# Transformer decoder layer: causal attention, MLP, masked cross-attention, mixture of experts

A Trainium2 kernel in raw Bass, and a series of changes to it. Each change is traced through the code, then its result is given.

The kernel runs three phases over 32 batch rows: causal self-attention with a gated MLP in groups of four rows, masked cross-attention row by row, and a mixture of six routed experts plus one shared expert. Each engine has its own instruction stream, and counting semaphores order the streams. In cross-attention the sync engine's DMAs stack high and low parts of queries and keys into `qst` and `kst`, with row `ROWS` carrying the negated row maximum, so that one matmul yields shifted scores. The tensor engine works in 12 slots per row: it masks and scores into three PSUM banks, the scalar engine takes exponentials into the `pr` buffers, and `weighted_values` accumulates them into bank 6. The vector engine finds maxima for the next row, and the three phases reuse the same SBUF space.

## The inputs

The reference program's inputs, by name, type and shape:

~~~text
x: float32 [32, 112, 256]
ctx_1024: float32 [32, 375, 256]
mask_BxSxS2_ik1: int32 [32, 112, 375]
L0_attn_norm1_w: float32 [256]
L0_attn_Wq: float32 [256, 256]
L0_attn_Wk: float32 [256, 256]
L0_attn_Wv: float32 [256, 256]
L0_attn_beta_w: float32 [256, 1]
L0_attn_beta_b: float32 [1]
L0_attn_Wo: float32 [256, 256]
L0_attn_alpha_logit: float32 [256]
L0_attn_norm2_w: float32 [256]
L0_attn_w_gate: float32 [256, 512]
L0_attn_w_up: float32 [256, 512]
L0_attn_w_down: float32 [512, 256]
L0_xattn_wq: float32 [256, 256]
L0_xattn_wk: float32 [256, 256]
L0_xattn_wv: float32 [256, 256]
L0_xattn_w_out: float32 [256, 256]
L0_ffn_gate_w: float32 [6, 256]
L0_ffn_gate_b: float32 [6]
L0_ffn_ew1: float32 [6, 256, 256]
L0_ffn_ew2: float32 [6, 256, 256]
L0_ffn_ew3: float32 [6, 256, 256]
L0_ffn_fc1: float32 [256, 256]
L0_ffn_fc2: float32 [256, 256]
L0_ffn_fc3: float32 [256, 256]
~~~

## The kernel

This version passes the check below. Parts that the changes do not touch are left out, as marked.

~~~python
from contextlib import ExitStack
import numpy as np
import concourse.bass as bass
from concourse import mybir
ALU = mybir.AluOpType
ACT = mybir.ActivationFunctionType
F32 = mybir.dt.float32
F32R = mybir.dt.float32r
BF16 = mybir.dt.bfloat16
I32 = mybir.dt.int32
AX = mybir.AxisListType.X
P = 128
B, T, D = 32, 112, 256
S2 = 375
HEADS, HD = 16, 16
FF = 512
NE, EW = 6, 256
GB = 4
G = B // GB
GT = GB * T
DC = D // P
FC = FF // P
KC = 3
KP = S2 // KC
S2E = S2 + 1
HPG = DC * (NE + 1)
FRONT = 4
LEVELS = (2, 4, 8, 16, 32, 64)
SLOTS = KC * HEADS // 4
PROBS = 4
BIG = float(2 ** 40)
PAIRS = HEADS // 2
PPC = PAIRS // DC
ROWS = 3 * 2 * HD
STAGES = 4
RB = 3
ROUNDS = (B - 3) // RB
DENSE = (3, 7)
HPB = 4
LN_EPS, RMS_EPS = 1e-5, 1e-6
M_SUNEG, M_LE, M_B1, M_BT = 0, 1, 2, 3
N_MASKS = 4 + len(LEVELS)
def shape_constants():
    t = np.arange(T)
    row, col = t[:, None], t[None, :]
    masks = np.zeros((T, N_MASKS, T), np.float32)
    masks[:, M_SUNEG] = np.where(col > row, -1.0, 0.0)
    masks[:, M_LE] = row <= col
# ... lines 49 to 56 left out
def decoder_layer(nc, io, out):
    with ExitStack() as ctx:
        def sb_in(scope):
            return lambda name, shape, dt=F32: scope.enter_context(nc.sbuf_tensor(name, shape, dt))
        def sem(name):
            return ctx.enter_context(nc.semaphore(name))
        sb = sb_in(ctx)
        psum = ctx.enter_context(nc.psum_tensor("psum", [P, 8, 512], F32))
# ... lines 65 to 120 left out
        with ExitStack() as scope:
            w2 = sb_in(scope)
            for name in ("xk", "xv"):
                wparts[name] = tuple(w2(f"w{name}_{part}", [P, DC, D], F32R) for part in ("hi", "lo"))
            ctxT = w2("ctxT", [P, DC, S2])
            chi = w2("chi", [P, DC, S2E], F32R)
            clo = w2("clo", [P, DC, S2E], F32R)
            maskq = w2("maskq", [T, S2], I32)
            maskk = w2("maskk", [KP, KC, T], I32)
            biasq = w2("biasq", [T, RB, S2])
            flagk = w2("flagk", [KP, RB, KC, T], BF16)
            negbig = w2("negbig", [KP, KP], BF16)
            h2 = w2("h2", [T, D])
            h2T = w2("h2T", [P, DC, T])
            qhi = w2("qhi", [P, DC, T], F32R)
            qlo = w2("qlo", [P, DC, T], F32R)
            khi = w2("khi", [P, DC, S2E], F32R)
            klo = w2("klo", [P, DC, S2E], F32R)
            smax = w2("smax", [T, PPC, DC, 2])
            junk = w2("junk", [T, 2, S2])
            w2("gap_a", [HEADS, S2E])
            negm = w2("negm", [HEADS, T], F32R)
            qst, kst, vaug = {}, {}, {}
            for i in (0, 2, 1):
                qst[i] = w2(f"qst{i}", [ROWS + 1, PPC, DC, 2, T], F32R)
                kst[i] = w2(f"kst{i}", [ROWS + 1, PPC, DC, S2E], F32R)
                w2(f"gap_k{i}", [P, PPC, DC, S2E])
                vaug[i] = w2(f"vaug{i}", [KP, KC, HEADS, 2 * HD])
            pr = [w2(f"pr{i}", [KP, HPB, T]) for i in range(PROBS)]
            pv = w2("pv", [P, HPB * T])
            rden = w2("rden", [T, HEADS, 1])
            on = w2("on", [T, HEADS, HD])
            onT = w2("onT", [P, DC, T])
        with ExitStack() as scope:
            w3 = sb_in(scope)
            h3 = w3("h3", [T, GB, D])
            h3hi = w3("h3hi", [P, DC, GT], F32R)
            h3lo = w3("h3lo", [P, DC, GT], F32R)
            ehi = [w3("ehi0", [P, NE + 1, DC, EW], F32R)]
            sg3 = w3("sg3", [P, 2, GT])
            rhi = w3("rhi", [P, DC, NE], F32R)
            rlo = w3("rlo", [P, DC, NE], F32R)
            ehi += [w3(f"ehi{i}", [P, NE + 1, DC, EW], F32R) for i in (1, 2)]
            elo = [w3(f"elo{i}", [P, NE + 1, DC, EW], F32R) for i in range(3)]
# ... lines 165 to 174 left out
        names = """x_in0 x_in w_in2 router_in c_in c_in2 masks_in setup_pool setup_act setup_dve alpha_t alpha_d w_hi w_lo
            bn1 var1 rs1 xn1 h1 blog ht_ps ht_hi ht_lo q_ps k_ps v_ps q_sb va_sb v_scan tanh_b ksq kscale_a root_b kscale_b kscale_c kscale
            kt_sb kT_ps vt_ps kT_sb vt_sb gram_ps aq_ps negs cmask tri0a tri0 aT_sb
            xps xsb tps_t tps_tt tri_up triT_up y_ps y_sb oT_ps oT_hi oT_lo wo_ps x1_sb x1_sq rms_a rms x_plus h2_sb h2t_ps h2t_hi h2t_lo
            g_ps u_ps silu hid hid_hi hid_lo down_ps x_mlp""".split()
        s = {n: sem(n) for n in names + [f"stage{i}" for i in range(STAGES)]}
        s2 = {n: sem("c_" + n) for n in """cleared ctx_in c_hi c_lo mask_in ready bn flags stat rs h hT_ps hT_sb q_ps q_hi q_lo k_ps k_hi k_lo v01_ps v_ps v_sb qst0 qst1 qst2 kst0 kst1 kst2
            max_ps smax mt_ps negm negm_in sc_ps exp pv_done pv_sb ot_ps rden on onT_ps onT_sb wo_ps x_new""".split()}
        s3 = {n: sem("e_" + n) for n in """bn stat rs h ht_ps ht_hi ht_lo lg_ps logit ex prob cmp rank sel wsum gate g_ps u_ps silu hid hid_hi hid_lo d_ps x_new x_out r_hi r_lo w_hi w_lo""".split()}
        block = ctx.enter_context(nc.Block())
        def cols(j, width=T):
            return slice(j * width, (j + 1) * width)
        def pair(stack, n):
            return stack[:, n % PPC, n // PPC]
        def head(stack, hd):
            return pair(stack, hd // 2)[:, hd % 2]
        def down_bank(e):
            return 0 if e < NE else 6
        def ht3_banks(g):
            return 4 if isinstance(g, int) and g == 0 else 2
        def max_bank(row, hd):
            return (2, 6)[hd % 2] if is_row(row, 0) else 4 + hd % 2
        def over_rows(mask):
            return masks[:, mask, :].unsqueeze(1).broadcast_to([T, GB, T])
        def wait_apart(eng, semaphore, value):
            eng.wait_ge(semaphore, value)
            eng.sem_inc(apart[eng.engine], 1)
        def ahead(t, par, rows):
            return t + (par + rows) // RB, (par + rows) % RB
        def filled(stack, t):
            return {"kst": 48, "qst": 96}[stack] * (t + 1)
        def split_weights():
            pieces = []
# ... lines 208 to 219 left out
        PIECES = len(pieces)
        READY = {"v": 3, "o": 4, "down": PIECES - 2, "xk": PIECES - 1, "xv": PIECES}
        def mlp_bank(m, alone):
            return 0 if alone and m % 2 == 0 else 4
        def is_row(b, row):
            return isinstance(b, int) and b == row
        @block.sync
        def _(sp):
            def load_x(g, done):
                sp.dma_start(x[:, g * GB:(g + 1) * GB, :], io["x"][g * GB:(g + 1) * GB].rearrange("b t d -> t b d")).then_inc(s[done], 16)
            def load_piece(k):
                if k >= STAGES:
                    sp.wait_ge(s["w_lo"], k - STAGES + 1)
                sp.dma_start(stage[:, k % STAGES], pieces[k][0]).then_inc(s[f"stage{k % STAGES}"], 16)
            load_x(0, "x_in0")
            for k in range(STAGES):
                load_piece(k)
            for tile, name in ((keep, "keep"), (masks, "masks")):
                sp.dma_start(tile[:], io[name]).then_inc(s["masks_in"], 16)
            for g in range(1, G):
                load_x(g, "x_in")
            for k in range(STAGES, PIECES):
                load_piece(k)
            for tile, name in ((xwq, "xwq"), (xwo, "xwo")):
                sp.dma_start(tile[:], io[name].rearrange("(c p) n -> p c n", p=P)).then_inc(s["w_in2"], 16)
            sp.dma_start(router[:], io["router"].rearrange("(c p) n -> p c n", p=P)).then_inc(s["router_in"], 16)
            def load_expert(k):
                n = PIECES + k
                if n - STAGES < PIECES:
                    sp.wait_ge(s["w_lo"], n - STAGES + 1)
                else:
                    sp.wait_ge(s3["w_lo"], k - STAGES + 1)
                sp.dma_start(stage[:, n % STAGES], io[("e1", "e3", "e2")[k % 3]][k // 3].rearrange("(c p) n -> p c n", p=P)).then_inc(s[f"stage{n % STAGES}"], 16)
            sp.wait_ge(s["vt_ps"], G)
            def load_context(t, par):
                b = t * RB + par
                if not is_row(b, 0):
                    sp.wait_ge(s2["c_lo"], b)
                sp.dma_start(ctxT[:], io["ctxT"][bass.ds(b, 1)].rearrange("a (c p) k -> p (a c) k", p=P)).then_inc(s2["ctx_in"], 16)
            def load_masks(t, par):
                b = t * RB + par
                if not is_row(b, 0):
                    sp.wait_ge(s2["flags"], b)
                ready = s2["mask_in"]
                sp.dma_start(maskq[:], io["mask"][bass.ds(b, 1)].rearrange("a q k -> (a q) k")).then_inc(ready, 16)
                sp.dma_start(maskk[:], io["maskT"][bass.ds(b, 1)].rearrange("a (c p) q -> p (a c) q", p=KP)).then_inc(ready, 16)
            def spread_heads(t, par):
                b = t * RB + par
                for src, r, ready in ((khi, 0, "k_hi"), (khi, 2, "k_hi"), (klo, 1, "k_lo")):
                    sp.wait_ge(s2[ready], DC * (b + 1))
                    sp.dma_start(kst[par][cols(r, 2 * HD)].bitcast(F32), src[:].bitcast(F32)).then_inc(s2[f"kst{par}"], 16)
                for src, r, ready in ((qhi, 0, "q_hi"), (qhi, 1, "q_hi"), (qlo, 2, "q_lo")):
                    sp.wait_ge(s2[ready], b + 1)
                    for e in range(2):
                        dst = qst[par][cols(2 * r + e, HD), :, :, e]
                        sp.dma_start(dst.bitcast(F32), src[cols(e, P // 2)].bitcast(F32)).then_inc(s2[f"qst{par}"], 16)
            def spread_max(t, par):
                b = t * RB + par
                sp.wait_ge(s2["negm"], b + 1)
                sp.dma_start(qst[par][ROWS:ROWS + 1].bitcast(F32), negm[:].bitcast(F32)).then_inc(s2["negm_in"], 16)
            def step(t, par, load=True, heads=True):
                if load:
                    load_masks(*ahead(t, par, 3))
                    load_context(*ahead(t, par, 3))
                if heads:
                    spread_heads(*ahead(t, par, 2))
                spread_max(*ahead(t, par, 1))
            load_context(0, 0)
            load_masks(0, 0)
            sp.wait_ge(s2["ready"], 1)
            load_context(0, 1)
            spread_heads(0, 0)
            load_masks(0, 1)
            sp.wait_ge(s["x_mlp"], G)
            load_context(0, 2)
            load_masks(0, 2)
            spread_max(0, 0)
            sp.wait_ge(s2["ready"], 2)
            spread_heads(0, 1)
            for k in range(STAGES):
# ... lines 300 to 309 left out
            with sp.Fori(0, G) as g:
                sp.wait_ge(s3["x_new"], (g + 1) * (NE + 1))
                sp.dma_start(out[bass.ds(g * GB, GB)].rearrange("b t d -> t b d"), x[:, bass.ds(g * GB, GB), :]).then_inc(s3["x_out"], 16)
            sp.wait_ge(s3["x_out"], 16 * G)
        @block.gpsimd
        def _(pool):
# ... lines 316 to 322 left out
            def powers(g):
                pool.wait_ge(s["var1"], g + 1)
                nc.gpsimd.tensor_tensor(rs[:], rs[:], half[:, 0:1, :].broadcast_to([T, 2, GB]), op=ALU.pow).then_inc(s["rs1"], 1)
# ... lines 326 to 333 left out
            def rsqrt(t, par):
                pool.wait_ge(s2["stat"], t * RB + par + 1)
                nc.gpsimd.tensor_tensor(rs[:, 0, 0:1], rs[:, 0, 0:1], half[:, 0, 0:1], op=ALU.pow).then_inc(s2["rs"], 1)
            def clear_stack(i):
                nc.gpsimd.memset(qst[i][0:ROWS].bitcast(F32), 0.0).then_inc(s2["cleared"], 1)
                pool.wait_ge(s2["cleared"], 2 * i + 1)
                nc.gpsimd.memset(kst[i][ROWS:ROWS + 1].bitcast(F32), 1.0).then_inc(s2["cleared"], 1)
                pool.wait_ge(s2["cleared"], 2 * i + 2)
            def stack_constants():
# ... lines 343 to 345 left out
                for part in (chi, clo):
                    nc.gpsimd.memset(part[:, :, S2:S2E].bitcast(F32), 0.0)
                nc.gpsimd.tensor_scalar(negbig[:], ident[0:KP, 0:KP], -BIG, None, ALU.mult).then_inc(s2["ready"], 1)
            def step(g, mlp=True, ahead=True):
                pool.wait_ge(s["negs"], g + 1)
                for n in range(len(LEVELS)):
                    nc.gpsimd.tensor_tensor(cT[:, n], negT[:], over_rows(M_BT + 1 + n), op=ALU.mult).then_inc(s["cmask"], 1)
                    if n == 2 and ahead:
                        powers(g + 1)
                if mlp:
                    add_attention(g - 1)
                if ahead:
                    root_beta(g + 1)
                    key_scale(g + 1)
                else:
                    stack_constants()
                    rsqrt(0, 0)
                wait_apart(pool, s["x1_sq"], g + 1)
                nc.gpsimd.tensor_scalar(small[:, 5], small[:, 5], 1.0 / D, RMS_EPS, ALU.mult, ALU.add).then_inc(s["rms_a"], 1)
                pool.wait_ge(s["rms_a"], g + 1)
                nc.gpsimd.tensor_tensor(small[:, 5], small[:, 5], half[:, 0, :], op=ALU.pow).then_inc(s["rms"], 1)
            def add_attention(g):
                pool.wait_ge(s["x1_sb"], g + 1)
                nc.gpsimd.tensor_tensor(x[:, bass.ds(g * GB, GB), :], x[:, bass.ds(g * GB, GB), :], x1[:], op=ALU.add).then_inc(s["x_plus"], 1)
# ... lines 370 to 382 left out
            def mask_bias(t, par):
                b = t * RB + par
                if not isinstance(b, int) or b >= RB:
                    pool.wait_ge(s2["sc_ps"], SLOTS * (b - RB + 1))
                wait_apart(pool, s2["mask_in"], 32 * (b + 1))
                nc.gpsimd.tensor_scalar(biasq[:, par, :], maskq[:], 1.0, -BIG, ALU.is_equal, ALU.mult)
                nc.gpsimd.tensor_scalar(flagk[:, par], maskk[:], 1.0, None, ALU.is_equal).then_inc(s2["flags"], 1)
            def step(t, par, power=True):
                mask_bias(*ahead(t, par, 2))
                if power:
                    rsqrt(*ahead(t, par, 3))
# ... lines 394 to 410 left out
            def rsqrt_group(g):
                pool.wait_ge(s3["stat"], g + 1)
                nc.gpsimd.tensor_tensor(rs[:, 0, :], rs[:, 0, :], half[:, 0, :], op=ALU.pow).then_inc(s3["rs"], 1)
            rsqrt_group(0)
            for stack in ("qst1", "kst1"):
                pool.wait_ge(s2[stack], filled(stack[:3], ROUNDS + 1))
            pool.wait_ge(s["router_in"], 16)
            nc.gpsimd.tensor_copy(rhi[:], router[:]).then_inc(s3["r_hi"], 1)
            pool.wait_ge(s3["r_hi"], 1)
            nc.gpsimd.tensor_tensor(rlo[:], router[:], rhi[:].bitcast(F32), op=ALU.subtract).then_inc(s3["r_lo"], 1)
            for k in range(3 * (NE + 1)):
                n = PIECES + k
                if k == 0:
                    pool.wait_ge(s2["pv_done"], SLOTS * (B - 1) + PROBS)
                if k == 6:
                    pool.wait_ge(s2["x_new"], B)
# ... lines 427 to 433 left out
        def _(pe):
            def transpose_in(src, b0, b1, done):
                for c in range(DC):
                    for j in range(GB):
# ... lines 438 to 446 left out
            def weight_cols(name, m):
                return [tuple(w[:, c, cols(m, P)] for w in wparts[name]) for c in range(DC)]
            def token_cols(parts, j, chunks=DC):
                return [tuple(part[:, c, cols(j)] for part in parts) for c in range(chunks)]
            def chunks_of(parts, chunks=DC):
                return [tuple(part[:, c] for part in parts) for c in range(chunks)]
            def transpose_h1(g):
                pe.wait_ge(s["h1"], g + 1)
                transpose_in(h, 2, 3, s["ht_ps"])
# ... lines 456 to 466 left out
            def project_v1(g, m):
                split_products(bank[m][:, 0:GT], zip(weight_cols("v", m), chunks_of((hThi, hTlo)))).then_inc(s["v_ps"], 1)
            def transpose_h2(p):
# ... lines 470 to 474 left out
                transpose_in(h2n, 4, 5, s["h2t_ps"])
            def gate(p, m, alone=False):
                if m == 0:
                    pe.wait_ge(s["h2t_lo"], p + 1)
# ... lines 479 to 482 left out
                split_products(bank[mlp_bank(m, alone)][:, 0:GT], zip(weight_cols("gate", m), chunks_of((h2Thi, h2Tlo)))).then_inc(s["g_ps"], 1)
            def up(p, m, alone=False):
                if not alone and m > 0:
                    pe.wait_ge(s["hid"], FC * p + m)
                split_products(bank[mlp_bank(m, alone) + 1][:, 0:GT], zip(weight_cols("up", m), chunks_of((h2Thi, h2Tlo)))).then_inc(s["u_ps"], 1)
            def gate_up(p, m):
                gate(p, m, alone=True)
                up(p, m, alone=True)
# ... lines 491 to 559 left out
            def project_o(g):
# ... lines 561 to 563 left out
                mm.then_inc(s["wo_ps"], 1)
            def step(g, mlp=True, ahead=True):
                p = g - 1
                transpose_k(g)
                project_v1(g, 0)
                products_of_keys(g)
                for n in range(len(LEVELS)):
                    double(g, n, mlp)
                    if n == 0:
                        transpose_v(g)
                    if mlp and n == 1:
                        transpose_h2(p)
                    if mlp and n >= 2:
                        gate(p, n - 2)
                if mlp:
                    up(p, FC - 1)
                solve_values(g)
                if ahead:
                    transpose_h1(g + 1)
                if mlp:
                    mlp_down(p, range(GB if ahead else GB // 2))
                attend(g)
                if ahead:
                    project_k1(g + 1)
                    project_q1(g + 1)
                else:
                    mlp_down(p, range(GB // 2, GB))
                project_o(g)
# ... lines 592 to 601 left out
            pe.wait_ge(s["w_in2"], 16 * 2)
            pe.nop().then_inc(s2["pv_done"], PROBS)
            def project_k(t, par, m):
                f = t * RB + par
                if m == 0:
                    pe.wait_ge(s2["c_lo"], f + 1)
                    if not is_row(f, 0):
                        pe.wait_ge(s2["v_sb"], 2 * f)
                split_products(bank[DENSE[m]][:, 0:S2E], zip(weight_cols("xk", m), chunks_of((chi, clo)))).then_inc(s2["k_ps"], 1)
            def transpose_h(t, par):
                f = t * RB + par
# ... lines 613 to 624 left out
            def project_v(t, par, part):
# ... lines 626 to 632 left out
                for c3 in ((0, 1), (2,))[part]:
                    keys = [(chi[:, c, cols(c3, KP)], clo[:, c, cols(c3, KP)]) for c in range(DC)]
                    mm = split_products(bank[DENSE[1 - part]][0:KP, cols(c3 % 2, D)], zip(keys, chunks_of(wparts["xv"])))
                mm.then_inc(s2[("v01_ps", "v_ps")[part]], 1)
            def row_max(t, par, heads):
                n = t * RB + par
                for hd in heads:
                    if hd == 0:
                        pe.wait_ge(s2[f"qst{par}"], filled("qst", t))
                        pe.wait_ge(s2[f"kst{par}"], filled("kst", t))
                        if not is_row(n, 0):
                            pe.wait_ge(s2["negm"], n)
                    if hd >= 2:
                        pe.wait_ge(s2["smax"], HEADS * n + hd - 1)
                    pe.matmul(bank[max_bank(n, hd)][0:T, 0:S2E], head(qst[par][0:ROWS], hd), pair(kst[par][0:ROWS], hd // 2), start=True, stop=True).then_inc(s2["max_ps"], 1)
            def transpose_max(t, par):
                n = t * RB + par
                pe.wait_ge(s2["smax"], HEADS * (n + 1))
                pe.transpose(bank[5][0:HEADS, 0:T], smax[:].rearrange("q h m e -> q (h m e)"), ident[0:T, 0:T]).then_inc(s2["mt_ps"], 1)
            def mask_scores(t, par, q):
                b = t * RB + par
                if q == 0:
                    pe.wait_ge(s2["negm_in"], 16 * (b + 1))
                    pe.wait_ge(s2["flags"], b + 1)
                pe.wait_ge(s2["exp"], SLOTS * b + q + 1)
                flags = flagk[:, par, q // HPB, :].unsqueeze(1).broadcast_to([KP, HPB, T])
                pe.matmul(bank[q % 3][0:KP, 0:GT], negbig[:], flags, start=True, stop=False, skip_group_check=True)
            def score(t, par, q, i):
                n = HPB // 2 * (q % HPB) + i
                both = pair(qst[par], n).rearrange("r e q -> r (e q)")
                mm = pe.matmul(bank[q % 3][0:KP, cols(i, 2 * T)], pair(kst[par], n)[:, cols(q // HPB, KP)], both, start=False, stop=True, skip_group_check=True)
                if i == HPB // 2 - 1:
                    mm.then_inc(s2["sc_ps"], 1)
            def weighted_values(t, par, q):
                b = t * RB + par
                c3 = q // HPB
                if q == 0 and not is_row(b, 0):
                    pe.wait_ge(s2["pv_sb"], b)
                pe.wait_ge(s2["exp"], SLOTS * b + q + 4)
                for i in range(HPB):
                    hd = HPB * (q % HPB) + i
                    row = 2 * HD * i
                    mm = pe.matmul(bank[6][row:row + 2 * HD, cols(hd // HPB)], vaug[par][:, c3, hd], pr[q % PROBS][:, i],
                                   start=q == 0, stop=c3 == KC - 1, skip_group_check=True)
                mm.then_inc(s2["pv_done"], 1)
            def transpose_o(t, par):
                p = t * RB + par
                pe.wait_ge(s2["pv_sb"], p + 1)
                if isinstance(p, int) and p >= B - 3:
                    pe.wait_ge(s2["v_sb"], 2 * B)
                    pe.wait_ge(s2["x_new"], p)
                else:
                    pe.wait_ge(s2["k_lo"], DC * (p + 3) + 1)
                for g4 in range(HPB):
                    mm = pe.transpose(bank[DENSE[0]][0:T, cols(g4, P)], pv[:, cols(g4)], ident[:])
                mm.then_inc(s2["ot_ps"], 1)
# ... lines 689 to 695 left out
                p = t * RB + par
                pe.wait_ge(s2["onT_sb"], p + 1)
                for c in range(DC):
                    mm = pe.matmul(bank[DENSE[0]][0:T, 0:D], onT[:, c], xwo[:, c], start=c == 0, stop=c == DC - 1)
                mm.then_inc(s2["wo_ps"], 1)
            def step(t, par, first=False, following=2):
                prev, nxt, far = ahead(t, par, -1), ahead(t, par, 1), ahead(t, par, 2)
                for q in range(SLOTS):
                    mask_scores(t, par, q)
                    score(t, par, q, 0)
                    if following >= 1 and q < HEADS // 2:
                        row_max(*nxt, (2 * q,))
                    score(t, par, q, 1)
                    if following >= 1 and q < HEADS // 2:
                        row_max(*nxt, (2 * q + 1,))
                    if q >= 2:
                        weighted_values(t, par, q - 2)
                    elif not first:
                        weighted_values(*prev, SLOTS - 2 + q)
                    if q in (1, 2) and following >= 2 and not first:
                        project_k(*far, q - 1)
                    if q == 3 and not first:
                        transpose_o(*prev)
                    if q == 4 and following >= 2:
                        transpose_h(*far)
                    if q == 5 and not first:
                        transpose_on(*prev)
                    if q == 6 and following >= 2:
                        project_q(*far)
                    if q == 7 and not first:
                        project_out(*prev)
                    if q == 8 and following >= 1:
                        transpose_max(*nxt)
                    if q == 8 and following == 0:
                        transpose_group(0)
                    if q == 8 and following >= 2:
                        project_v(*far, 0)
                        project_v(*far, 1)
# ... lines 734 to 738 left out
            def half_expert(g, e, m, w):
                it = DC * e + m
                b0, done, left = ((4, "g_ps", "silu"), (6, "u_ps", "hid"))[w]
                if e == 0 and m == 0 and w == 0:
                    pe.wait_ge(s3["ht_lo"], g + 1)
                    pe.wait_ge(s3["r_lo"], 1)
                if m == 0:
                    pe.wait_ge(s3["w_lo"], 3 * e + w + 1)
                if it >= 2:
                    pe.wait_ge(s3[left], HPG * g + it - 1)
                elif w == 1 and m == 0 and not (isinstance(g, int) and g == 0):
                    pe.wait_ge(s3["x_new"], (NE + 1) * g)
                parts = [(wp[w][:, e, c, cols(m, P)], hp[:, c]) for wp, hp in ((ehi, h3hi), (elo, h3hi), (ehi, h3lo)) for c in range(DC)]
                for n, (wp, hp) in enumerate(parts):
                    mm = pe.matmul(bank[b0 + it % 2][:, 0:GT], wp, hp, start=n == 0, stop=n == len(parts) - 1)
                    if n == len(parts) - 1:
                        mm.then_inc(s3[done], 1)
                    if e == 0:
                        route(g, (2 * m + w) * len(parts) + n)
# ... lines 758 to 815 left out
            transpose_max(0, 0)
            project_v(0, 1, 0)
            project_v(0, 1, 1)
            project_k(0, 2, 0)
            project_k(0, 2, 1)
            pe.wait_ge(s2["ready"], 2)
            for par in range(RB):
                step(0, par, first=par == 0)
            with pe.Fori(1, ROUNDS) as t:
                for par in range(RB):
                    step(t, par)
            for par in range(RB):
                step(ROUNDS, par)
            step(ROUNDS + 1, 0, following=1)
            step(ROUNDS + 1, 1, following=0)
            for q in (SLOTS - 2, SLOTS - 1):
                weighted_values(ROUNDS + 1, 1, q)
            half_expert(0, 0, 0, 0)
            transpose_o(ROUNDS + 1, 1)
            half_expert(0, 0, 1, 0)
            transpose_on(ROUNDS + 1, 1)
            half_expert(0, 0, 0, 1)
            project_out(ROUNDS + 1, 1)
            half_expert(0, 0, 1, 1)
            experts(0, True)
            with pe.Fori(1, G - 1) as g:
                experts(g, True)
            experts(G - 1, False)
        @block.scalar
        def _(act):
            act.dma_start(ident[:], io["ident"]).then_inc(s["c_in"], 16)
            for n, name in enumerate(("L0_attn_norm1_w", "L0_attn_norm2_w", "L0_attn_alpha_logit")):
                act.dma_start(pcol[:, n, :], io[name]).then_inc(s["c_in"], 16)
# ... lines 849 to 865 left out
            def high_h2(p):
                act.wait_ge(s["h2t_ps"], p + 1)
                nc.scalar.copy(h2Thi[:], psum[:, 4:6, 0:GT]).then_inc(s["h2t_hi"], 1)
            def silu1(p, m, alone=False):
                act.wait_ge(s["g_ps"], FC * p + m + 1)
                if m >= 2:
# ... lines 872 to 903 left out
            def beta_tanh(g):
                act.wait_ge(s["blog"], GB * (g + 1))
                nc.scalar.activation(small[:, 0], blogit[:], ACT.Tanh, bias=betab[:, 1:2], scale=0.5).then_inc(s["tanh_b"], 1)
            def step(g, mlp=True, ahead=True):
                p = g - 1
                act.wait_ge(s["kT_ps"], g + 1)
                nc.scalar.copy(kT[:], psum[:, 2:4, 0:GT]).then_inc(s["kT_sb"], 1)
                if mlp:
                    squares(p)
                act.wait_ge(s["v_ps"], DC * (g + 1))
                for m in range(DC):
                    last = nc.scalar.activation(va[:, m], bank[m][:, 0:GT], ACT.Copy, scale=alpha[:, 0, m:m + 1])
                last.then_inc(s["va_sb"], 1)
                for n in range(len(LEVELS)):
                    for u in range(2):
                        act.wait_ge(s["xps"], 2 * len(LEVELS) * g + 2 * n + u + 1)
                        nc.scalar.copy(xq[:, 2 * u:2 * u + 2], bank[6 + u][0:T, 0:2 * T]).then_inc(s["xsb"], 1)
                    if n == 1:
                        scale_values(g)
                    if mlp and n == 1:
                        high_h2(p)
                    if mlp and n >= 3:
                        silu1(p, n - 3)
                        high_hidden1(p, n - 3)
                    if not mlp:
                        high_weights(READY["o"] + n)
                    if ahead and n == FC:
                        beta_tanh(g + 1)
                if mlp:
                    silu1(p, FC - 1)
                    high_hidden1(p, FC - 1)
                if not ahead:
                    for k in range(READY["down"], PIECES):
                        high_weights(k)
                act.wait_ge(s["y_ps"], g + 1)
                nc.scalar.copy(y[:].rearrange("t (u j) d -> t u (j d)", u=2), psum[0:T, 0:2, :]).then_inc(s["y_sb"], 1)
                if ahead:
                    high_h1(g + 1)
                else:
                    act.wait_ge(s2["ready"], 1)
                    high_context(0, 0)
                act.wait_ge(s["oT_ps"], g + 1)
                nc.scalar.copy(oThi[:], psum[:, 6:8, 0:GT]).then_inc(s["oT_hi"], 1)
                if ahead:
                    scale_keys(g + 1)
# ... lines 949 to 963 left out
            def high_k(t, par, m):
                f = t * RB + par
                act.wait_ge(s2["k_ps"], DC * f + m + 1)
                if m == 0 and not is_row(f, 0):
                    before = ahead(t, par, -1)
                    act.wait_ge(s2[f"kst{before[1]}"], filled("kst", before[0]))
                    act.wait_ge(s2[f"qst{before[1]}"], filled("qst", before[0]))
                nc.scalar.copy(khi[:, m], bank[DENSE[m]][:, 0:S2E]).then_inc(s2["k_hi"], 1)
            def copy_h(t, par):
                act.wait_ge(s2["hT_ps"], t * RB + par + 1)
# ... lines 974 to 977 left out
            def copy_v(t, par, part):
                act.wait_ge(s2[("v01_ps", "v_ps")[part]], t * RB + par + 1)
                if part == 0:
                    nc.scalar.copy(vaug[par][:, 0:2, :, 0:HD], bank[DENSE[1]][0:KP, :].rearrange("k (c h d) -> k c h d", c=2, d=HD)).then_inc(s2["v_sb"], 1)
                else:
                    nc.scalar.copy(vaug[par][:, 2, :, 0:HD], bank[DENSE[0]][0:KP, 0:D].rearrange("k (h d) -> k h d", d=HD)).then_inc(s2["v_sb"], 1)
            def negate_max(t, par):
                act.wait_ge(s2["mt_ps"], t * RB + par + 1)
                nc.scalar.mul(negm[:], bank[5][0:HEADS, 0:T], -1.0).then_inc(s2["negm"], 1)
            def exponentials(t, par, q):
                done = SLOTS * (t * RB + par) + q
                act.wait_ge(s2["sc_ps"], done + 1)
                act.wait_ge(s2["pv_done"], done + 1)
                nc.scalar.activation(pr[q % PROBS][:].rearrange("k i q -> k (i q)"), bank[q % 3][0:KP, 0:GT], ACT.Exp, scale=1.0 / HD ** 0.5).then_inc(s2["exp"], 1)
            def copy_pv(t, par):
                p = t * RB + par
                act.wait_ge(s2["pv_done"], SLOTS * (p + 1) + PROBS)
                nc.scalar.copy(pv[:], bank[6][:, 0:GT]).then_inc(s2["pv_sb"], 1)
            def copy_on(t, par):
# ... lines 997 to 1003 left out
            def high_expert(k):
                n = PIECES + k
                act.wait_ge(s[f"stage{n % STAGES}"], 16 * (n // STAGES + 1))
                nc.scalar.copy(ehi[k % 3][:, k // 3], stage[:, n % STAGES]).then_inc(s3["w_hi"], 1)
            def step(t, par, first=False, following=2, context=True):
                prev, nxt, far = ahead(t, par, -1), ahead(t, par, 1), ahead(t, par, 2)
                for q in range(SLOTS):
                    exponentials(t, par, q)
                    if q == 1 and not first:
                        copy_pv(*prev)
                    if q in (1, 2) and following >= 2:
                        high_k(*far, q - 1)
                    if q == 4 and following >= 2:
                        copy_h(*far)
                    if q == 5 and not first:
                        copy_on(*prev)
                    if q == 6 and following >= 2:
                        high_q(*far)
                    if q == 8 and following >= 1:
                        negate_max(*nxt)
                    if q == 8 and following >= 2:
                        copy_v(*far, 0)
                    if q == 9 and following >= 2:
                        copy_v(*far, 1)
                    if q == 9 and context:
                        high_context(*ahead(t, par, 3))
                    if q in (3, 5, 7) and following == 0:
                        high_expert((q + 3) // 2)
                    if q == 9 and following == 0:
                        high_h(0)
# ... lines 1034 to 1068 left out
            for stack in ("qst1", "kst1"):
                act.wait_ge(s2[stack], filled(stack[:3], ROUNDS + 1))
            high_expert(1)
            act.wait_ge(s2["sc_ps"], SLOTS * (B - 1))
            high_expert(2)
            step(ROUNDS + 1, 1, following=0, context=False)
            copy_pv(ROUNDS + 1, 1)
            copy_on(ROUNDS + 1, 1)
            def high_hidden(g, it):
# ... lines 1078 to 1081 left out
                nc.scalar.copy(hid3hi[:, e % 2, m], hid3[:, it % 2]).then_inc(s3["hid_hi"], 1)
            def experts(g, ahead, split=False):
                for it in range(HPG):
                    act.wait_ge(s3["g_ps"], HPG * g + it + 1)
# ... lines 1086 to 1105 left out
        def _(dve):
# ... lines 1107 to 1163 left out
            def low_h2(p):
                dve.wait_ge(s["h2t_hi"], p + 1)
                nc.vector.tensor_tensor(h2Tlo[:], psum[:, 4:6, 0:GT], h2Thi[:].bitcast(F32), op=ALU.subtract).then_inc(s["h2t_lo"], 1)
            def hidden1(p, m, alone=False):
                dve.wait_ge(s["silu"], FC * p + m + 1)
                dve.wait_ge(s["u_ps"], FC * p + m + 1)
# ... lines 1170 to 1185 left out
            def step(g, mlp=True, ahead=True):
                p = g - 1
                NL = len(LEVELS)
# ... lines 1189 to 1281 left out
            def x_row(b):
                return x[:, bass.ds(b, 1), :].rearrange("t a d -> t (a d)")
# ... lines 1284 to 1294 left out
            def low_k(t, par, m):
                dve.wait_ge(s2["k_hi"], DC * (t * RB + par) + m + 1)
                nc.vector.tensor_tensor(klo[:, m], bank[DENSE[m]][:, 0:S2E], khi[:, m].bitcast(F32), op=ALU.subtract).then_inc(s2["k_lo"], 1)
            def low_q(t, par):
                dve.wait_ge(s2["q_hi"], t * RB + par + 1)
                nc.vector.tensor_tensor(qlo[:], bank[DENSE[1]][:, 2 * T:4 * T].rearrange("p (m q) -> p m q", m=DC), qhi[:].bitcast(F32), op=ALU.subtract).then_inc(s2["q_lo"], 1)
            def maxima(t, par, heads):
                n = t * RB + par
                for hd in heads:
                    if hd == 0:
                        dve.wait_ge(s2["flags"], n + 1)
                    if hd >= 2:
                        dve.wait_ge(s2["smax"], HEADS * n + hd - 1)
                    wait_apart(dve, s2["max_ps"], HEADS * n + hd + 1)
                    nc.vector.tensor_tensor_reduce(out=junk[:, hd % 2, :], in0=bank[max_bank(n, hd)][0:T, 0:S2], in1=biasq[:, par, :], scale=1.0, scalar=-3e38,
                                                   op0=ALU.add, op1=ALU.max, accum_out=head(smax, hd).unsqueeze(1)).then_inc(s2["smax"], 1)
            def normalise_heads(t, par):
                p = t * RB + par
                dve.wait_ge(s2["ot_ps"], p + 1)
                o = bank[DENSE[0]][0:T, :].rearrange("q (h d) -> q h d", h=HEADS)
                nc.vector.reciprocal(rden[:], o[:, :, HD:HD + 1]).then_inc(s2["rden"], 1)
                dve.wait_ge(s2["rden"], p + 1)
                nc.vector.tensor_tensor(on[:], o[:, :, 0:HD], rden[:].broadcast_to([T, HEADS, HD]), op=ALU.mult).then_inc(s2["on"], 1)
            def add_row(t, par):
                p = t * RB + par
# ... lines 1320 to 1332 left out
            def low_h(g):
                dve.wait_ge(s3["ht_hi"], g + 1)
                nc.vector.tensor_tensor(h3lo[:], psum[:, ht3_banks(g):ht3_banks(g) + 2, 0:GT], h3hi[:].bitcast(F32), op=ALU.subtract).then_inc(s3["ht_lo"], 1)
            def step(t, par, first=False, following=2, norm=True):
                prev, nxt, far = ahead(t, par, -1), ahead(t, par, 1), ahead(t, par, 2)
                for q in range(SLOTS):
                    if following >= 1 and q < HEADS // 2:
                        maxima(*nxt, (2 * q, 2 * q + 1))
                    if q in (2, 3) and following >= 2:
                        low_k(*far, q - 2)
                    if q == 4 and not first:
                        normalise_heads(*prev)
                    if q == 7 and following >= 2:
                        low_q(*far)
                    if q == 7 and not first:
                        add_row(*prev)
                if norm:
                    normalise(*ahead(t, par, 3))
                    low_context(*ahead(t, par, 3))
# ... lines 1352 to 1457 left out
                        if ahead and e == FRONT:
                            normalise_group(g + 1)
                if ahead:
                    low_h(g + 1)
                accumulate(g, NE)
                dve.wait_ge(s3["x_new"], (NE + 1) * (g + 1))
            dve.wait_ge(s2["x_new"], B)
            with dve.Fori(0, G - 1) as g:
                experts(g, True)
            experts(G - 1, False)
def kernel(**inputs):
    import concourse.bacc as bacc
    from concourse.bass_utils import run_bass_kernel_spmd
    f = {n: np.ascontiguousarray(a) for n, a in inputs.items()}
    by_pair = (DC, PPC, 2, HD)
    def split_heads(w):
        return np.ascontiguousarray(w.T.reshape(D, *by_pair).transpose(0, 1, 3, 4, 2).reshape(D, D))
    arrays = {n: f[n] for n in (
        "x", "L0_attn_norm1_w", "L0_attn_Wq", "L0_attn_Wk", "L0_attn_Wv", "L0_attn_beta_b", "L0_attn_Wo",
        "L0_attn_alpha_logit", "L0_attn_norm2_w", "L0_attn_w_gate", "L0_attn_w_up", "L0_attn_w_down", "L0_ffn_gate_b")}
    arrays["beta_row"] = f["L0_attn_beta_w"].reshape(D)
    arrays["norm1_row"] = f["L0_attn_norm1_w"].reshape(D)
    for n in ("L0_attn_norm1_w", "L0_attn_norm2_w", "L0_attn_alpha_logit"):
        arrays[n] = np.ascontiguousarray(f[n].reshape(DC, P).T)
    arrays["mask"] = f["mask_BxSxS2_ik1"]
    arrays["maskT"] = np.ascontiguousarray(f["mask_BxSxS2_ik1"].transpose(0, 2, 1))
    arrays["ctxT"] = np.ascontiguousarray(f["ctx_1024"].transpose(0, 2, 1))
    arrays["xwq"] = split_heads(f["L0_xattn_wq"])
    arrays["xwk"] = split_heads(f["L0_xattn_wk"])
    arrays["xwv"] = np.ascontiguousarray(f["L0_xattn_wv"].T)
    arrays["xwo"] = np.ascontiguousarray(f["L0_xattn_w_out"].T)
    arrays["router"] = np.ascontiguousarray(f["L0_ffn_gate_w"].T)
    arrays["e1"] = np.ascontiguousarray(np.concatenate([f["L0_ffn_ew1"].transpose(0, 2, 1), f["L0_ffn_fc1"].T[None]]))
    arrays["e3"] = np.ascontiguousarray(np.concatenate([f["L0_ffn_ew3"].transpose(0, 2, 1), f["L0_ffn_fc2"].T[None]]))
    arrays["e2"] = np.ascontiguousarray(np.concatenate([f["L0_ffn_ew2"].transpose(0, 2, 1), f["L0_ffn_fc3"].T[None]]))
    arrays.update(shape_constants())
    nc = bacc.Bacc("TRN2", target_bir_lowering=False, num_devices=1)
    io = {n: nc.dram_tensor(f"in_{n}", a.shape, mybir.dt.from_np(a.dtype), kind="ExternalInput").ap() for n, a in arrays.items()}
    out = nc.dram_tensor("out", (B, T, D), F32, kind="ExternalOutput").ap()
    decoder_layer(nc, io, out)
    r = run_bass_kernel_spmd(nc, [{f"in_{n}": a for n, a in arrays.items()}], core_ids=[0])
    return r.results[0]["out"]
~~~

## The check

Each version is built for the chip and then run in the instruction-level simulator with its race detector on. The run must end, and the outputs must be finite and agree with the reference within bounds. A version can fail by a data race (a PSUM bank conflict among them), a semaphore race, a deadlock, NaN or inf, wrong values, a read of memory that it has not written, or a refusal by the build. The simulator fills memory that was never written with NaN and refuses most reads of bytes that still belong to an earlier tile.

## Change 1, to the kernel above

~~~diff
--- before.py
+++ after.py
@@ -136,13 +136,13 @@
             qlo = w2("qlo", [P, DC, T], F32R)
             khi = w2("khi", [P, DC, S2E], F32R)
             klo = w2("klo", [P, DC, S2E], F32R)
-            smax = w2("smax", [T, PPC, DC, 2])
+            smax = w2("smax", [T, 2, PPC, DC])
             junk = w2("junk", [T, 2, S2])
             w2("gap_a", [HEADS, S2E])
             negm = w2("negm", [HEADS, T], F32R)
             qst, kst, vaug = {}, {}, {}
             for i in (0, 2, 1):
-                qst[i] = w2(f"qst{i}", [ROWS + 1, PPC, DC, 2, T], F32R)
+                qst[i] = w2(f"qst{i}", [ROWS + 1, 2, PPC, DC, T], F32R)
                 kst[i] = w2(f"kst{i}", [ROWS + 1, PPC, DC, S2E], F32R)
                 w2(f"gap_k{i}", [P, PPC, DC, S2E])
                 vaug[i] = w2(f"vaug{i}", [KP, KC, HEADS, 2 * HD])
@@ -187,7 +187,9 @@
         def pair(stack, n):
             return stack[:, n % PPC, n // PPC]
         def head(stack, hd):
-            return pair(stack, hd // 2)[:, hd % 2]
+            return pair(stack[:, hd % 2], hd // 2)
+        def both(stack, n):
+            return stack[:, :, n % PPC, n // PPC]
         def down_bank(e):
             return 0 if e < NE else 6
         def ht3_banks(g):
@@ -267,11 +269,12 @@
                 b = t * RB + par
                 for src, r, ready in ((khi, 0, "k_hi"), (khi, 2, "k_hi"), (klo, 1, "k_lo")):
                     sp.wait_ge(s2[ready], DC * (b + 1))
-                    sp.dma_start(kst[par][cols(r, 2 * HD)].bitcast(F32), src[:].bitcast(F32)).then_inc(s2[f"kst{par}"], 16)
+                    dst = kst[par][r:ROWS:3]
+                    sp.dma_start(dst.bitcast(F32), src[:].bitcast(F32)).then_inc(s2[f"kst{par}"], 16)
                 for src, r, ready in ((qhi, 0, "q_hi"), (qhi, 1, "q_hi"), (qlo, 2, "q_lo")):
                     sp.wait_ge(s2[ready], b + 1)
                     for e in range(2):
-                        dst = qst[par][cols(2 * r + e, HD), :, :, e]
+                        dst = qst[par][3 * e + r:ROWS:6, e]
                         sp.dma_start(dst.bitcast(F32), src[cols(e, P // 2)].bitcast(F32)).then_inc(s2[f"qst{par}"], 16)
             def spread_max(t, par):
                 b = t * RB + par
@@ -659,8 +662,7 @@
                 pe.matmul(bank[q % 3][0:KP, 0:GT], negbig[:], flags, start=True, stop=False, skip_group_check=True)
             def score(t, par, q, i):
                 n = HPB // 2 * (q % HPB) + i
-                both = pair(qst[par], n).rearrange("r e q -> r (e q)")
-                mm = pe.matmul(bank[q % 3][0:KP, cols(i, 2 * T)], pair(kst[par], n)[:, cols(q // HPB, KP)], both, start=False, stop=True, skip_group_check=True)
+                mm = pe.matmul(bank[q % 3][0:KP, cols(i, 2 * T)], pair(kst[par], n)[:, cols(q // HPB, KP)], both(qst[par], n), start=False, stop=True, skip_group_check=True)
                 if i == HPB // 2 - 1:
                     mm.then_inc(s2["sc_ps"], 1)
             def weighted_values(t, par, q):
@@ -1470,8 +1472,8 @@
     from concourse.bass_utils import run_bass_kernel_spmd
     f = {n: np.ascontiguousarray(a) for n, a in inputs.items()}
     by_pair = (DC, PPC, 2, HD)
-    def split_heads(w):
-        return np.ascontiguousarray(w.T.reshape(D, *by_pair).transpose(0, 1, 3, 4, 2).reshape(D, D))
+    def split_heads(w, order):
+        return np.ascontiguousarray(w.T.reshape(D, *by_pair).transpose(0, 1, *order).reshape(D, D))
     arrays = {n: f[n] for n in (
         "x", "L0_attn_norm1_w", "L0_attn_Wq", "L0_attn_Wk", "L0_attn_Wv", "L0_attn_beta_b", "L0_attn_Wo",
         "L0_attn_alpha_logit", "L0_attn_norm2_w", "L0_attn_w_gate", "L0_attn_w_up", "L0_attn_w_down", "L0_ffn_gate_b")}
@@ -1482,8 +1484,8 @@
     arrays["mask"] = f["mask_BxSxS2_ik1"]
     arrays["maskT"] = np.ascontiguousarray(f["mask_BxSxS2_ik1"].transpose(0, 2, 1))
     arrays["ctxT"] = np.ascontiguousarray(f["ctx_1024"].transpose(0, 2, 1))
-    arrays["xwq"] = split_heads(f["L0_xattn_wq"])
-    arrays["xwk"] = split_heads(f["L0_xattn_wk"])
+    arrays["xwq"] = split_heads(f["L0_xattn_wq"], (3, 4, 2))
+    arrays["xwk"] = split_heads(f["L0_xattn_wk"], (4, 3, 2))
     arrays["xwv"] = np.ascontiguousarray(f["L0_xattn_wv"].T)
     arrays["xwo"] = np.ascontiguousarray(f["L0_xattn_w_out"].T)
     arrays["router"] = np.ascontiguousarray(f["L0_ffn_gate_w"].T)
~~~

The change makes the head parity the outer axis of `smax` and `qst`, interleaves the stacked rows of `qst` and `kst`, and reorders the `xwk` columns to suit. Two things are to be checked: whether `spread_heads` puts matching query and key components on the same row, and whether the flattened `smax` order agrees with the order in which `spread_max` fills `qst`.

`split_heads` views a weight column as `(DC, PPC, 2, HD)`, here (m, h, e, d). Order `(3, 4, 2)` puts the query on partition 64e + 4d + h of chunk m; order `(4, 3, 2)` puts the key on partition 8d + 4e + h. The key DMA folds 128 partitions into 32 rows of four pairs, so row index 2d + e lands on `kst` row 3(2d + e) + r. The query DMA sends component d of half e to `qst[par][3 * e + r:ROWS:6, e]`, row 6d + 3e + r. The two rows are equal for every r, and the other parity's rows keep the zeros of `clear_stack`.

`smax` is `[T, 2, PPC, DC]`, and `head` addresses it as [e, h, m]. The string `"q h m e -> q (h m e)"` only names axes and flattens them as stored, giving column 8e + 2h + m. `transpose_max` makes that the `negm` row, and `spread_max` copies 16 such rows into `qst` row 96, whose axes run e, h, m, q. `both` reads e before q at fixed h and m, the column order in which `score` filled the bank before.

Verdict: it passes the check.

Result: the version passed the check.

## Change 2, on top of change 1

~~~diff
--- before.py
+++ after.py
@@ -27,7 +27,7 @@
 FRONT = 4
 LEVELS = (2, 4, 8, 16, 32, 64)
 SLOTS = KC * HEADS // 4
-PROBS = 4
+PROBS = 6
 BIG = float(2 ** 40)
 PAIRS = HEADS // 2
 PPC = PAIRS // DC
@@ -144,9 +144,14 @@
             for i in (0, 2, 1):
                 qst[i] = w2(f"qst{i}", [ROWS + 1, 2, PPC, DC, T], F32R)
                 kst[i] = w2(f"kst{i}", [ROWS + 1, PPC, DC, S2E], F32R)
-                w2(f"gap_k{i}", [P, PPC, DC, S2E])
+                if i == 0:
+                    w2("gap_k0", [P, DC * T * 2])
+                    pr = [w2(f"pr{n}", [KP, HPB, T]) for n in range(PROBS - 4)]
+                    w2("gap_k3", [P, PPC * DC * S2E - DC * T * 2 - (PROBS - 4) * HPB * T])
+                else:
+                    w2(f"gap_k{i}", [P, PPC, DC, S2E])
                 vaug[i] = w2(f"vaug{i}", [KP, KC, HEADS, 2 * HD])
-            pr = [w2(f"pr{i}", [KP, HPB, T]) for i in range(PROBS)]
+            pr += [w2(f"pr{n}", [KP, HPB, T]) for n in range(PROBS - 4, PROBS)]
             pv = w2("pv", [P, HPB * T])
             rden = w2("rden", [T, HEADS, 1])
             on = w2("on", [T, HEADS, HD])
@@ -274,7 +279,7 @@
                 for src, r, ready in ((qhi, 0, "q_hi"), (qhi, 1, "q_hi"), (qlo, 2, "q_lo")):
                     sp.wait_ge(s2[ready], b + 1)
                     for e in range(2):
-                        dst = qst[par][3 * e + r:ROWS:6, e]
+                        dst = qst[par][cols(2 * r + e, HD), :, :, e]
                         sp.dma_start(dst.bitcast(F32), src[cols(e, P // 2)].bitcast(F32)).then_inc(s2[f"qst{par}"], 16)
             def spread_max(t, par):
                 b = t * RB + par
@@ -651,7 +656,7 @@
             def transpose_max(t, par):
                 n = t * RB + par
                 pe.wait_ge(s2["smax"], HEADS * (n + 1))
-                pe.transpose(bank[5][0:HEADS, 0:T], smax[:].rearrange("q h m e -> q (h m e)"), ident[0:T, 0:T]).then_inc(s2["mt_ps"], 1)
+                pe.transpose(bank[5][0:HEADS, 0:T], smax[:].rearrange("q e h m -> q (e h m)"), ident[0:T, 0:T]).then_inc(s2["mt_ps"], 1)
             def mask_scores(t, par, q):
                 b = t * RB + par
                 if q == 0:
@@ -710,10 +715,12 @@
                     score(t, par, q, 1)
                     if following >= 1 and q < HEADS // 2:
                         row_max(*nxt, (2 * q + 1,))
-                    if q >= 2:
-                        weighted_values(t, par, q - 2)
-                    elif not first:
-                        weighted_values(*prev, SLOTS - 2 + q)
+                    if q % HPB == 1 and q > HPB:
+                        for earlier in range(q - HPB - 1, q - 1):
+                            weighted_values(t, par, earlier)
+                    elif q == 1 and not first:
+                        for earlier in range(SLOTS - HPB, SLOTS):
+                            weighted_values(*prev, earlier)
                     if q in (1, 2) and following >= 2 and not first:
                         project_k(*far, q - 1)
                     if q == 3 and not first:
@@ -830,7 +837,7 @@
                 step(ROUNDS, par)
             step(ROUNDS + 1, 0, following=1)
             step(ROUNDS + 1, 1, following=0)
-            for q in (SLOTS - 2, SLOTS - 1):
+            for q in range(SLOTS - HPB, SLOTS):
                 weighted_values(ROUNDS + 1, 1, q)
             half_expert(0, 0, 0, 0)
             transpose_o(ROUNDS + 1, 1)
~~~

The change raises `PROBS` to six with two `pr` buffers inside the `gap_k0` space, issues `weighted_values` in groups of four, writes `qst` rows in contiguous blocks and relabels the `smax` axes. Two things are to be checked: whether each `qst` row holds the component that the same `kst` row holds, and whether the relocated `pr` buffers share no bytes with data still in use.

In the version it starts from, `xwk` columns run d, e, h, and `kst[par][r:ROWS:3]` puts key component d of parity e on row 6d + 3e + r. The query DMA now targets `qst[par][cols(2 * r + e, HD), :, :, e]`, row 32r + 16e + d. Row 1 thus holds `qhi` component 1 against `klo` component 0. In `[ROWS + 1, 2, PPC, DC, T]` the last `e` also selects the chunk instead of the parity. The 16 × 2 × 4 × 112 elements still equal 64 × 2 × 112, so the copy fits, but head 8's query lands at parity 0, pair 1, chunk 0, where `head` and `both` read head 2.

The `pr` place holds: 1,792 bytes of gap, two buffers of 1,792 and 6,656 of `gap_k3` make the former 12,032. Those bytes fall under experts 2 and 3 of `elo[0]`, and gpsimd waits for `x_new` of all rows at `k == 6`.

`row_max` and `score` multiply the same mismatched stacks, so the exponentials stay finite while the attention weights are wrong.

Verdict: it gives wrong values.

Result: the version gave wrong values.

~~~text
output 0 (32, 112, 256): relative error 5.259e-02 (under 2e-2 is asked for); farthest at (21, 36, 96): -6.136925220489502 for -2.116650104522705
~~~

## Change 3, on top of change 1

This one passes the check and is taken as given; later changes start from it.

~~~diff
--- before.py
+++ after.py
@@ -651,7 +651,7 @@
             def transpose_max(t, par):
                 n = t * RB + par
                 pe.wait_ge(s2["smax"], HEADS * (n + 1))
-                pe.transpose(bank[5][0:HEADS, 0:T], smax[:].rearrange("q h m e -> q (h m e)"), ident[0:T, 0:T]).then_inc(s2["mt_ps"], 1)
+                pe.transpose(bank[5][0:HEADS, 0:T], smax[:].rearrange("q e h m -> q (e h m)"), ident[0:T, 0:T]).then_inc(s2["mt_ps"], 1)
             def mask_scores(t, par, q):
                 b = t * RB + par
                 if q == 0:
~~~

## Change 4, on top of change 3

~~~diff
--- before.py
+++ after.py
@@ -27,7 +27,7 @@
 FRONT = 4
 LEVELS = (2, 4, 8, 16, 32, 64)
 SLOTS = KC * HEADS // 4
-PROBS = 4
+PROBS = 6
 BIG = float(2 ** 40)
 PAIRS = HEADS // 2
 PPC = PAIRS // DC
@@ -144,9 +144,14 @@
             for i in (0, 2, 1):
                 qst[i] = w2(f"qst{i}", [ROWS + 1, 2, PPC, DC, T], F32R)
                 kst[i] = w2(f"kst{i}", [ROWS + 1, PPC, DC, S2E], F32R)
-                w2(f"gap_k{i}", [P, PPC, DC, S2E])
+                if i == 0:
+                    w2("gap_k0", [P, DC * T * 2])
+                    pr = [w2(f"pr{n}", [KP, HPB, T]) for n in range(PROBS - 4)]
+                    w2("gap_k3", [P, PPC * DC * S2E - DC * T * 2 - (PROBS - 4) * HPB * T])
+                else:
+                    w2(f"gap_k{i}", [P, PPC, DC, S2E])
                 vaug[i] = w2(f"vaug{i}", [KP, KC, HEADS, 2 * HD])
-            pr = [w2(f"pr{i}", [KP, HPB, T]) for i in range(PROBS)]
+            pr += [w2(f"pr{n}", [KP, HPB, T]) for n in range(PROBS - 4, PROBS)]
             pv = w2("pv", [P, HPB * T])
             rden = w2("rden", [T, HEADS, 1])
             on = w2("on", [T, HEADS, HD])
@@ -269,8 +274,7 @@
                 b = t * RB + par
                 for src, r, ready in ((khi, 0, "k_hi"), (khi, 2, "k_hi"), (klo, 1, "k_lo")):
                     sp.wait_ge(s2[ready], DC * (b + 1))
-                    dst = kst[par][r:ROWS:3]
-                    sp.dma_start(dst.bitcast(F32), src[:].bitcast(F32)).then_inc(s2[f"kst{par}"], 16)
+                    sp.dma_start(kst[par][cols(r, 2 * HD)].bitcast(F32), src[:].bitcast(F32)).then_inc(s2[f"kst{par}"], 16)
                 for src, r, ready in ((qhi, 0, "q_hi"), (qhi, 1, "q_hi"), (qlo, 2, "q_lo")):
                     sp.wait_ge(s2[ready], b + 1)
                     for e in range(2):
@@ -710,10 +714,12 @@
                     score(t, par, q, 1)
                     if following >= 1 and q < HEADS // 2:
                         row_max(*nxt, (2 * q + 1,))
-                    if q >= 2:
-                        weighted_values(t, par, q - 2)
-                    elif not first:
-                        weighted_values(*prev, SLOTS - 2 + q)
+                    if q % HPB == 1 and q > HPB:
+                        for earlier in range(q - HPB - 1, q - 1):
+                            weighted_values(t, par, earlier)
+                    elif q == 1 and not first:
+                        for earlier in range(SLOTS - HPB, SLOTS):
+                            weighted_values(*prev, earlier)
                     if q in (1, 2) and following >= 2 and not first:
                         project_k(*far, q - 1)
                     if q == 3 and not first:
@@ -830,7 +836,7 @@
                 step(ROUNDS, par)
             step(ROUNDS + 1, 0, following=1)
             step(ROUNDS + 1, 1, following=0)
-            for q in (SLOTS - 2, SLOTS - 1):
+            for q in range(SLOTS - HPB, SLOTS):
                 weighted_values(ROUNDS + 1, 1, q)
             half_expert(0, 0, 0, 0)
             transpose_o(ROUNDS + 1, 1)
~~~

The change raises `PROBS` to six with two `pr` buffers inside the `gap_k0` space, issues `weighted_values` in groups of four, and writes `kst` rows in contiguous blocks. Two things are to be checked: whether the waits on `pv_done` and `exp` order every reuse of `pr` without a cycle, and whether each `kst` row holds the component that the same `qst` row holds.

Count slots s through the rows, 12 per row. `pe.nop()` gives `pv_done` six counts and `exponentials` of s waits for s + 1, so for `weighted_values` of s − 6, the earlier reader of the same `pr`. A group runs in slot g, where q is 1, 5 or 9, and covers g − 5 to g − 2. Slot s − 6 is therefore issued in slot s − 1 or before, ahead of the score of s that `sc_ps` already demands. The group's highest `exp` count is g + 2, the count that `mask_scores` of g + 1 asks for too. These waits form no cycle.

`xwk` columns run d, e, h, so the key's partition divided by four is 2d + e. `kst[par][cols(r, 2 * HD)]` now puts it on row 32r + 2d + e. The query DMA still fills row 6d + 3e + r. Row 1 therefore pairs `khi` component 0 of odd heads with `qhi` component 0 of even heads, and row 32 pairs `klo` component 0 with `qlo` component 5. Every head sums products of unrelated components, so the softmax weights are wrong.

Verdict: it gives wrong values.

Result: the version gave wrong values.

~~~text
output 0 (32, 112, 256): relative error 5.161e-02 (under 2e-2 is asked for); farthest at (16, 10, 90): -3.539630651473999 for 0.4808943271636963
~~~

## Change 5, on top of change 3

~~~diff
--- before.py
+++ after.py
@@ -144,9 +144,14 @@
             for i in (0, 2, 1):
                 qst[i] = w2(f"qst{i}", [ROWS + 1, 2, PPC, DC, T], F32R)
                 kst[i] = w2(f"kst{i}", [ROWS + 1, PPC, DC, S2E], F32R)
-                w2(f"gap_k{i}", [P, PPC, DC, S2E])
+                if i == 0:
+                    w2("gap_k0", [P, DC * T * 2])
+                    pr = [w2(f"pr{n}", [KP, HPB, T]) for n in range(PROBS - 4)]
+                    w2("gap_k3", [P, PPC * DC * S2E - DC * T * 2 - (PROBS - 4) * HPB * T])
+                else:
+                    w2(f"gap_k{i}", [P, PPC, DC, S2E])
                 vaug[i] = w2(f"vaug{i}", [KP, KC, HEADS, 2 * HD])
-            pr = [w2(f"pr{i}", [KP, HPB, T]) for i in range(PROBS)]
+            pr += [w2(f"pr{n}", [KP, HPB, T]) for n in range(PROBS - 4, PROBS)]
             pv = w2("pv", [P, HPB * T])
             rden = w2("rden", [T, HEADS, 1])
             on = w2("on", [T, HEADS, HD])
@@ -710,10 +715,12 @@
                     score(t, par, q, 1)
                     if following >= 1 and q < HEADS // 2:
                         row_max(*nxt, (2 * q + 1,))
-                    if q >= 2:
-                        weighted_values(t, par, q - 2)
-                    elif not first:
-                        weighted_values(*prev, SLOTS - 2 + q)
+                    if q % HPB == 1 and q > HPB:
+                        for earlier in range(q - HPB - 1, q - 1):
+                            weighted_values(t, par, earlier)
+                    elif q == 1 and not first:
+                        for earlier in range(SLOTS - HPB, SLOTS):
+                            weighted_values(*prev, earlier)
                     if q in (1, 2) and following >= 2 and not first:
                         project_k(*far, q - 1)
                     if q == 3 and not first:
@@ -830,7 +837,7 @@
                 step(ROUNDS, par)
             step(ROUNDS + 1, 0, following=1)
             step(ROUNDS + 1, 1, following=0)
-            for q in (SLOTS - 2, SLOTS - 1):
+            for q in range(SLOTS - HPB, SLOTS):
                 weighted_values(ROUNDS + 1, 1, q)
             half_expert(0, 0, 0, 0)
             transpose_o(ROUNDS + 1, 1)
~~~

The change issues `weighted_values` in groups of four slots and declares `gap_k3` and the `pr` buffers through expressions in `PROBS`, which stays at four. Two things are to be checked: whether the `pv_done` waits of `exponentials` and the `exp` waits of the tensor engine can always be met with four `pr` buffers, and whether the split declarations keep every later buffer at its former address.

Count slots s through the rows, 12 per row. With four initial counts in `pv_done`, `exponentials` of s waits for `weighted_values` of s − 4. The group in slot g (q of 1, 5 or 9) covers g − 5 to g − 2. Its highest `exp` count, g + 2, stands for `exponentials` of g − 2, which needs slot g − 6, the last of the previous group. `exponentials` of g − 1 needs slot g − 5, and the tensor engine reaches that after `mask_scores` of g, whose count stands for slot g − 3. In between, at slot 8, `project_v` reads the `chi` and `clo` that `project_k` already waited for, its banks 7 and 3 last served `low_q` and `project_out`, which need the scalar engine's `high_q` of slot 6 and `copy_on` of slot 5, and `copy_v` comes after it. `copy_pv` in slot 1 gets the previous row's slots 8 to 11 from that slot's group; the tail issues the last row's. The waits are met.

With `PROBS - 4` zero no buffer enters the gap. `gap_k0` has 448 elements and `gap_k3` has 3,008 − 448 = 2,560, together the former 12,032 bytes. `pr +=` then declares all four buffers after the last `vaug`, so later addresses stand.

Verdict: it passes the check.

Result: the version passed the check.
